# Decoder layer: self-attention, cross-attention, expert-choice routing and mixture-of-experts feed-forward

A Trainium2 kernel in raw Bass, and a series of changes to it. Each change is traced through the code, then its result is given.

The kernel runs a transformer decoder layer in phases: self-attention, cross-attention, routing and experts. Each phase gives every engine its own program in a block, and semaphores order the engines; `wait_apart` also orders Pool instructions among themselves. Attention goes over 16 units of 8 batch rows in a software pipeline, where Vector and Pool normalize and spread operands for the next unit while the current one is computed. Routing finds a probability threshold for each expert in 15 rounds: Vector, Pool and Scalar count the hits of three candidates into `cntx`, TensorE sums the counts over each expert's partitions into `ps_c`, and Vector updates `thrx`. The experts phase moves 128-row tiles through a ring of 12 row buffers and scatters the results to the output.

## The inputs

The reference program's inputs, by name, type and shape:

~~~text
x: float32 [128, 64, 128]
ctx_1024: float32 [128, 64, 128]
mask_1x1xSxS2_ik0: int32 [1, 1, 64, 64]
L0_attn_Wq: float32 [128, 128]
L0_attn_bq: float32 [128]
L0_attn_Wk: float32 [128, 128]
L0_attn_bk: float32 [128]
L0_attn_Wv: float32 [128, 128]
L0_attn_bv: float32 [128]
L0_attn_Wo: float32 [128, 128]
L0_attn_bo: float32 [128]
L0_attn_et_gate: float32 [1, 1, 1]
L0_attn_is_gate: float32 [1, 1, 1]
L0_attn_time_bias: float32 [1, 1, 500]
L0_xattn_wq: float32 [128, 128]
L0_xattn_bq: float32 [128]
L0_xattn_wk: float32 [128, 128]
L0_xattn_bk: float32 [128]
L0_xattn_wv: float32 [128, 128]
L0_xattn_bv: float32 [128]
L0_xattn_wo: float32 [128, 128]
L0_xattn_bo: float32 [128]
L0_ffn_Wg: float32 [128, 8]
L0_ffn_W1: float32 [8, 128, 256]
L0_ffn_W2: float32 [8, 256, 128]
~~~

## The kernel

This version passes the check below. Parts that the changes do not touch are left out, as marked.

~~~python
from contextlib import ExitStack
import concourse.bass as bass
from concourse import mybir
F32 = mybir.dt.float32
BF16 = mybir.dt.bfloat16
I32 = mybir.dt.int32
ALU = mybir.AluOpType
ACT = mybir.ActivationFunctionType
AX = mybir.AxisListType
P = 128
B, T, D = 128, 64, 128
H, HD = 16, 8
C = P // 32
G = H // C
NPAIR = C // 2
UB = 8
UNITS = B // UB
UT = UB * T // P
SW = G * T
OW = HD + 1
OB = H * OW
E, FF = 8, 256
TILES = B * T // P
CAP = B * T // E
NT = TILES + E
ROW = D + 4
MEAN, RSTD, WEIGHT, INDEX = range(D, ROW)
BITS = 30
ROUNDS = BITS // 2
RING = 12
EPS = 1e-5
MASKED = -1e30
def known(v):
    return isinstance(v, int)
def wait(eng, sem, value):
    if not known(value) or value > 0:
        eng.wait_ge(sem, value)
def wait_apart(eng, sem, value):
    wait(eng, sem, value)
    if not known(value):
        eng.nop(nofuse=True)
def at_most(value, most):
    return min(value, most) if known(value) else value
def live(n, count):
    return not known(n) or 0 <= n < count
def units(eng, unit):
    unit(-1, 1)
    unit(0, 0)
    unit(1, 1)
    with eng.Fori(1, UNITS // 2 - 1) as k:
        unit(2 * k, 0)
        unit(2 * k + 1, 1)
    unit(UNITS - 2, 0)
    unit(UNITS - 1, 1)
    unit(UNITS, 0)
    unit(UNITS + 1, 1)
NEWTON = 3
def guess_rstd(nc, dve, var, veps, guess, moments_ready, guessed, i):
    dve.wait_ge(moments_ready, UT * (i + 1))
    nc.vector.tensor_scalar(veps, var, EPS, None, ALU.add).then_inc(guessed, 1)
    dve.wait_ge(guessed, 3 * i + 1)
    nc.vector.tensor_scalar(guess.bitcast(I32), veps.bitcast(I32), 1, None, ALU.arith_shift_right).then_inc(guessed, 1)
    dve.wait_ge(guessed, 3 * i + 2)
    nc.vector.tensor_scalar(guess.bitcast(I32), guess.bitcast(I32), -1.0, float(0x5F3759DF), ALU.mult, ALU.add).then_inc(guessed, 1)
def refine_rstd(nc, pool, veps, y, t, guessed, refined, i):
    wait_apart(pool, guessed, 3 * i + 3)
    for k in range(NEWTON):
        done = 4 * NEWTON * i + 4 * k
        if k:
            wait_apart(pool, refined, done)
        nc.gpsimd.tensor_tensor(t, y, y, ALU.mult).then_inc(refined, 1)
        wait_apart(pool, refined, done + 1)
        nc.gpsimd.tensor_tensor(t, t, veps, ALU.mult).then_inc(refined, 1)
        wait_apart(pool, refined, done + 2)
        nc.gpsimd.tensor_scalar(t, t, -0.5, 1.5, ALU.mult, ALU.add).then_inc(refined, 1)
        wait_apart(pool, refined, done + 3)
        nc.gpsimd.tensor_tensor(y, y, t, ALU.mult).then_inc(refined, 1)
def x_of(m, i):
    return m.x[:, bass.ds(i, 1), :, :].rearrange("p o q n -> p (o q) n")
class Memory:
    def __init__(self, nc):
        self.nc = nc
        self.ctx = ExitStack()
    def sb(self, name, shape, dt=F32):
        return self.ctx.enter_context(self.nc.sbuf_tensor(name, shape, dt))
    def ps(self, name, shape, dt=F32):
        return self.ctx.enter_context(self.nc.psum_tensor(name, shape, dt))
    def sem(self, name):
        return self.ctx.enter_context(self.nc.semaphore(name))
def other_rows(jj):
    return slice(64 * (1 - jj), 64 * (1 - jj) + 64)
def lay_table(nc, m, table, laid):
    for u in range(2):
        for jj in range(NPAIR):
            r = other_rows(jj)
            nc.vector.tensor_copy(m.kexp[r, u, :, jj, :, :], table[r, :].unsqueeze(1).unsqueeze(1).broadcast_to([64, UB, G, T]))\
                .then_inc(laid, 1)
def setup(nc, a, m):
    with ExitStack() as stack:
# ... lines 100 to 119 left out
        @block.sync
        def _(sp):
            for out, in_ in first_loads:
                sp.dma_start(out, in_).then_inc(first_loaded, 16)
            for out, in_ in loads:
                sp.dma_start(out, in_).then_inc(loaded, 16)
            sp.wait_ge(first_loaded, 16 * len(first_loads))
            sp.wait_ge(loaded, 16 * len(loads))
        @block.gpsimd
        def _(pool):
            nc.gpsimd.memset(m.qexp[:, :, :, :, :], 0.0).then_inc(zeroed, 1)
            nc.gpsimd.memset(m.vb[:, :, :, :, :, :], 0.0).then_inc(zeroed, 1)
            pool.wait_ge(zeroed, 2)
            for gh in range(2):
                nc.gpsimd.memset(m.vb[64 * gh:64 * gh + 64, :, :, :, gh, HD:OW], 1.0).then_inc(zeroed, 1)
            pool.wait_ge(zeroed, 4)
            nc.gpsimd.memset(m.pad[:, 0:INDEX], 0.0).then_inc(padded, 1)
            nc.gpsimd.memset(m.pad[:, INDEX:ROW].bitcast(I32), B * T).then_inc(padded, 1)
        @block.scalar
        def _(act):
            act.wait_ge(first_loaded, 16 * len(first_loads))
            nc.scalar.activation(m.gates[:, 2:3], m.gates[:, 0:1], ACT.Sigmoid).then_inc(gate, 1)
            act.wait_ge(zeroed, 1)
            for u in range(2):
                for jj in range(NPAIR):
                    r = other_rows(jj)
                    nc.scalar.activation(m.qexp[r, u, :, 2 * jj:2 * jj + 2, :].rearrange("p b c q -> p b (c q)"),
                                         m.dup[r, :].unsqueeze(1).broadcast_to([64, UB, 2 * T]), ACT.Copy).then_inc(laid, 1)
        @block.vector
        def _(dve):
            dve.wait_ge(first_loaded, 16 * len(first_loads))
            nc.vector.memset(m.ones[:, :], 1.0)
            nc.vector.memset(m.onesb[:, :], 1.0)
            nc.vector.tensor_copy(m.beforeb[:, :], m.before[:, :])
            dve.wait_ge(gate, 1)
            nc.vector.tensor_scalar(m.tb[:, :], m.tb[:, :], m.gates[:, 2:3], m.gates[:, 1:2], ALU.mult, ALU.add).then_inc(table, 1)
            dve.wait_ge(table, 1)
            lay_table(nc, m, m.tb, laid)
            dve.wait_ge(loaded, 16 * len(loads))
            nc.vector.tensor_copy(m.maskf[:, :], m.maski[:, :]).then_inc(tmask, 1)
            dve.wait_ge(tmask, 1)
            nc.vector.tensor_scalar(m.maskf[:, :], m.maskf[:, :], 0.0, MASKED, ALU.is_equal, ALU.mult).then_inc(tmask, 1)
            for n in range(2):
                nc.vector.tensor_scalar(m.bkg[:, n, :], m.gmask[:, :], m.bqk[:, n, 1:2], None, ALU.mult).then_inc(tmask, 1)
def attention(nc, a, m, cross):
    n_att = 1 if cross else 0
    pre = "cross_" if cross else "self_"
    with ExitStack() as stack:
# ... lines 168 to 219 left out
        def po_view(pair):
            return po[pair % 2][:, 0:2 * OB].rearrange("p (b h j w) -> p b h j w", b=2, h=H // 2, j=2)
        def turn_context(eng, j, q, moved):
            rows = 64 * j + 16 * q
            for d in range(HD):
                eng.dma_start(m.ctxt[d:P:HD, H // 2 * j:H // 2 * (j + 1), q, :], m.ctx[rows:rows + 16, :, d, :]).then_inc(moved, 16)
        def bank(j):
            return job[j % 2]
        @block.sync
        def _(sp):
            def unit(su, u):
                f, fu = su + 1, 1 - u
                if not live(f, UNITS):
                    return
                if cross:
                    wait(sp, x1_ready, f - 1)
                    sp.dma_start(xin[:, fu, :, :], a["x_rows"][bass.ds(f, 1)].rearrange("o b n -> (o b) n")
                                 .rearrange("b (q n) -> b q n", q=UT)).then_inc(x_loaded[fu], 16)
                    wait(sp, ct_ready, f - 1)
                    sp.dma_start(cin[:, fu, :, :], a["ctx_tiles"][bass.ds(f, 1)].rearrange("o t p n -> (o p) t n"))\
                        .then_inc(c_loaded[fu], 16)
                    if known(f) and f < 2:
                        for q in range(UT if f else UT - 1):
                            turn_context(sp, f, q, ctx_moved[f])
                else:
                    wait(sp, xn_ready, UT * (f - 1))
                    sp.dma_start(xin[:, fu, :, :], a["x_tiles"][bass.ds(f, 1)].rearrange("o t p n -> (o p) t n"))\
                        .then_inc(x_loaded[fu], 16)
            units(sp, unit)
            if not cross:
                sp.dma_start(m.sorted.rearrange("(t p) n -> p t n", p=P), m.pad[:, :].unsqueeze(1).broadcast_to([P, NT, ROW]))\
                    .then_inc(m.filled, 16)
        @block.gpsimd
        def _(pool):
            def unit(su, u):
                f, fu = su + 1, 1 - u
                if not cross:
                    if live(f, UNITS):
                        refine_rstd(nc, pool, veps[:, :], rstd[:, :], newton[:, :], guessed, refined, f)
                        spread_k(f, fu)
                    return
                if live(f, UNITS):
                    if known(f) and f == 0:
                        turn_context(pool, 0, UT - 1, ctx_moved_by_pool)
                        pool.wait_ge(ctx_moved_by_pool, 16 * HD)
                        move_ctx(0)
                    pool.wait_ge(x_loaded[fu], 16 * (pair_of(f) + 1))
                    nc.gpsimd.tensor_tensor(xin[:, fu, :, :], xin[:, fu, :, :], bo_tiles(0), ALU.add).then_inc(x_biased, 1)
                z = f - 3
                if live(z, UNITS):
                    refine_rstd(nc, pool, veps2[:, :], rstd2[:, :], newton2[:, :], guessed2, refined2, z)
                    wait_apart(pool, refined2, 4 * NEWTON * (z + 1))
                    for src, col in ((moments2[:, :, 0], MEAN), (rstd2[:, :], RSTD)):
                        nc.gpsimd.tensor_copy(m.rows[:, bass.ds(z, 1), :, col].rearrange("p o q -> p (o q)"), src).then_inc(kept, 1)
                if live(f, UNITS):
                    refine_rstd(nc, pool, veps[:, :], rstd[:, :], newton[:, :], guessed, refined, f)
                    pool.wait_ge(xn_ready, UT * (f + 1))
                    nc.gpsimd.tensor_tensor(x_of(m, f), x_of(m, f), bo_tiles(1), ALU.add).then_inc(x1_biased, 1)
                    spread_k(f, fu)
                if live(f + 1, UNITS):
                    move_ctx(f + 1)
            def spread_k(f, fu):
                wait_apart(pool, k_copied, f + 1)
                wait_apart(pool, refined, 4 * NEWTON * (f + 1))
                if cross:
                    wait_apart(pool, x1_biased, f + 1)
                for g in range(G):
                    nc.gpsimd.tensor_scalar(m.kexp[64:128, fu, :, 1, g, :], kt[64:128, :].rearrange("p (b k) -> p b k", b=UB),
                                            m.gmask[64:128, g:g + 1], m.bkg[64:128, n_att, g:g + 1], ALU.mult, ALU.add)\
                        .then_inc(k_ready_by_pool, 1)
                wait_apart(pool, k_ready_by_pool, G * (f + 1))
            def move_ctx(f):
                if known(f) and f == 0:
                    pool.wait_ge(ctx_moved[0], 16 * HD * (UT - 1))
                if known(f) and f == 2:
                    pool.wait_ge(ctx_moved[1], 16 * HD * UT)
                wait(pool, y_ready, f)
                nc.gpsimd.tensor_copy(yctx[:, :, :], m.ctxt[:, bass.ds(f, 1), :, :].rearrange("p o q b -> p (o q) b"))\
                    .then_inc(y_copied, 1)
            def bo_tiles(n):
                return m.bo_row[:, n, :].unsqueeze(1).broadcast_to([P, UT, D])
            def pair_of(f):
                if known(f):
                    return f // 2
                return pairs[0]
            pairs = [None]
            unit(-1, 1)
            unit(0, 0)
            unit(1, 1)
            with pool.Fori(1, UNITS // 2 - 1) as k:
                pairs[0] = k
                unit(2 * k, 0)
                pairs[0] = k + 1
                unit(2 * k + 1, 1)
# ... lines 314 to 318 left out
        def _(pe):
            def scores(n, c, su, u):
# ... lines 321 to 323 left out
                if c == 0:
                    wait(pe, q_ready, su + 1)
                    wait(pe, k_ready, G * (su + 1))
                    wait(pe, k_ready_by_pool, G * (su + 1))
                    if cross and known(su) and su == 0:
                        pe.wait_ge(laid, 2 * NPAIR)
# ... lines 330 to 333 left out
            def turn(n, c):
                if not live(n, B):
                    return
                wait(pe, probs_ready, n + 1)
                wait(pe, turned_copied, n - 1)
                for i in range(4):
                    last = nc.tensor.transpose(pt[c % 2][:, i, :], sh[:, c % 4, P * i:P * i + P], m.ident[:, :])
                last.then_inc(turned, 1)
# ... lines 342 to 356 left out
            def turn_tiles(out, tiles, sem_):
                for t in range(UT):
                    last = nc.tensor.transpose(out[:, P * t:P * t + P], tiles[:, t, :], m.ident[:, :])
                last.then_inc(sem_, 1)
            def turn_x(f, fu, j):
                pe.wait_ge(xn_ready, UT * (f + 1))
                turn_tiles(bank(j), xn, xt_ready)
            def project_q(f, fu, j):
                pe.wait_ge(xt_copied, f + 1)
                nc.tensor.matmul(bank(j)[:, :], wq, xnt[:, :], start=True, stop=True).then_inc(q_done, 1)
            def project_k(f, fu, j):
                pe.wait_ge(ct_copied if cross else xt_copied, f + 1)
                if cross:
                    pe.wait_ge(xt_copied, f + 1)
                nc.tensor.matmul(bank(j)[:, :], wk, kvt[:, :], start=True, stop=True).then_inc(k_done, 1)
            def project_v(f, fu, j):
                pe.wait_ge(q_ready, f + 1)
                for gh in range(2):
                    w = wv.rearrange("p (gp g c) -> p gp g c", g=2, c=C * HD)[:, :, gh, :]
                    for b in range(UB):
                        last = nc.tensor.matmul(bank(j)[64 * gh:64 * gh + 64, T * b:T * b + T].rearrange("p (g c) -> p g c", g=G // 2),
                                                kvt[:, T * b:T * b + T], w, start=True, stop=True)
                last.then_inc(v_done, 1)
# ... lines 380 to 392 left out
            def cross_front(f, fu, c):
                if live(f, UNITS):
# ... lines 395 to 401 left out
                    if c == 1:
                        wait(pe, v_ready, 2 * f)
                        wait(pe, o_added, f - 2)
                        pe.wait_ge(c_loaded[fu], 16 * ((f // 2 if known(f) else pair[0]) + 1))
                        turn_tiles(bank(1), cin[:, fu, :, :], ct_ready)
                    if c == 3:
# ... lines 408 to 448 left out
            def unit(su, u):
                f, fu = su + 1, 1 - u
                for c in range(UB):
                    n = UB * su + c
                    scores(n, c, su, u)
                    turn(n - 2, (c - 2) % 8)
                    c3 = (c - 3) % 8
                    values(n - 3, c3, u if c >= 3 else fu, su if c >= 3 else su - 1)
                    (cross_front if cross else self_front)(f, fu, c)
# ... lines 458 to 470 left out
        def _(act):
            def unit(su, u):
                f, fu = su + 1, 1 - u
                for c in range(UB):
                    n = UB * su + c
                    if live(f, UNITS):
                        if cross and c == 2:
                            act.wait_ge(ct_ready, f + 1)
                            nc.scalar.activation(ct[:, :], bank(1)[:, :], ACT.Copy).then_inc(ct_copied, 1)
                        if c == (4 if cross else 3):
                            act.wait_ge(xt_ready, f + 1)
                            if cross:
                                wait(act, k_ready, G * f)
                                wait(act, k_ready_by_pool, G * f)
                                nc.scalar.activation(xnt[:, :].rearrange("p (b q) -> p q b", q=UT),
                                                     bank(2)[:, :].rearrange("p (q b) -> p q b", q=UT), ACT.Copy).then_inc(xt_copied, 1)
                            else:
                                nc.scalar.activation(xnt[:, :], bank(0)[:, :], ACT.Copy).then_inc(xt_copied, 1)
                        if c == 5:
                            act.wait_ge(k_done, f + 1)
                            if cross:
                                act.wait_ge(q_done, f + 1)
                            wait(act, k_ready, G * f)
                            wait(act, k_ready_by_pool, G * f)
                            nc.scalar.activation(kt[:, :], bank(4 if cross else 2)[:, :], ACT.Copy).then_inc(k_copied, 1)
                        for g in {5: (0,), 6: (1, 2), 7: (3,)}.get(c, ()):
                            act.wait_ge(k_copied, f + 1)
                            nc.scalar.activation(m.kexp[0:64, fu, :, 0, g, :], kt[0:64, :].rearrange("p (b k) -> p b k", b=UB), ACT.Identity,
                                                 bias=m.bkg[0:64, n_att, g:g + 1], scale=m.gmask[0:64, g:g + 1]).then_inc(k_ready, 1)
                    if cross and c == 6 and live(f - 3, UNITS):
                        wait(act, xn2_turned, f - 2)
                        wait(act, logits_ready, f - 3)
                        nc.scalar.activation(xn2t[:, :], bank(6)[:, :], ACT.Copy).then_inc(xn2_copied, 1)
                    if cross and c == 7 and live(f - 2, UNITS):
                        wait(act, c2_turned, f - 1)
                        wait(act, o_ready, f - 2)
                        for j in range(2):
                            for bp in range(2):
                                nc.scalar.activation(c2t[64 * j:64 * j + 64, :, bp, :],
                                                     bank(6)[64 * bp:64 * bp + 64, :].rearrange(
                                                         "p (b j q) -> p b j q", j=2, q=T)[:, :, j, :],
                                                     ACT.Copy).then_inc(c2_copied, 1)
                    if live(n - 2, B):
                        wait(act, turned, n - 1)
                        wait(act, out_ready, n - 3)
                        nc.scalar.activation(pts[:, c % 2, :, :], pt[c % 2][:, :, :], ACT.Copy).then_inc(turned_copied, 1)
                    if live(n, B):
                        wait(act, shifted, n + 1)
                        nc.scalar.activation(sh[:, c % 4, :], sh[:, c % 4, :], ACT.Exp).then_inc(probs_ready, 1)
            units(act, unit)
        @block.vector
        def _(dve):
            def x_tiles(f, fu):
                if cross:
                    return [x_of(m, f)[:, t, :] for t in range(UT)]
                return [xin[:, fu, t, :] for t in range(UT)]
            def moments_x(f, fu):
                src = x_tiles(f, fu)
                for t in range(UT):
                    nc.vector.bn_stats(stats[:, t, :], src[t]).then_inc(stats_ready, 1)
                for t in range(UT):
                    wait_apart(dve, stats_ready, UT * f + t + 1)
                    nc.vector.bn_aggr(moments[:, t, :], stats[:, t, :]).then_inc(moments_ready, 1)
                guess_rstd(nc, dve, moments[:, :, 1], veps[:, :], rstd[:, :], moments_ready, guessed, f)
            def norm_x(f, fu):
                dve.wait_ge(refined, 4 * NEWTON * (f + 1))
                wait(dve, xt_ready, f)
                src = x_tiles(f, fu)
                for t in range(UT):
                    nc.vector.tensor_scalar(xn[:, t, :], src[t], moments[:, t, 0:1], rstd[:, t:t + 1], ALU.subtract, ALU.mult)\
                        .then_inc(xn_ready, 1)
            def spread_q(f, fu, j):
                dve.wait_ge(q_done, f + 1)
                for c in range(C):
                    r = slice(32 * c, 32 * c + 32)
                    nc.vector.tensor_scalar(m.qexp[r, fu, :, c, :], bank(j)[r, :].rearrange("p (b q) -> p b q", b=UB),
                                            m.bqk[r, n_att, 0:1], HD ** -0.5, ALU.add, ALU.mult)\
                        .then_inc(*((q_ready, 1) if c == C - 1 else (q_part, 1)))
            q_part = sem("q_part")
            def spread_v(f, fu, j):
                dve.wait_ge(v_done, f + 1)
                for gh in range(2):
                    r = slice(64 * gh, 64 * gh + 64)
                    view = lambda t: t.rearrange("p (x c d) -> p x c d", c=C, d=HD)
                    out = m.vb[r, fu, :, :, gh, 0:HD].rearrange("p (x j) c d -> p x (j c) d", j=NPAIR)
                    nc.vector.tensor_tensor(out, view(bank(j)[r, :]), view(m.bv[r, n_att, :]), ALU.add).then_inc(v_ready, 1)
            def late(f, c):
# ... lines 558 to 569 left out
                if c == 3:
                    wait(dve, refined2, 4 * NEWTON * (z + 1))
                    wait(dve, xn2_turned, z)
                    for t in range(UT):
# ... lines 574 to 579 left out
            def front(f, fu, c):
# ... lines 581 to 595 left out
                else:
                    if c == 0:
                        dve.wait_ge(x_loaded[fu], 16 * (f // 2 + 1 if known(f) else pair[0] + 1))
                        moments_x(f, fu)
                    if c == 2:
# ... lines 601 to 616 left out
            def normalize(n, c, su, u):
# ... lines 618 to 622 left out
                o = po_view(c // 2)
                nc.vector.reciprocal(rec[:, :, :, :], o[:, :, :, :, HD]).then_inc(recip_ready, 1)
                dve.wait_ge(recip_ready, pairs_done)
                for j in range(2):
# ... lines 627 to 635 left out
            def add_out(f, fu, c):
                if cross and c == 7 and live(f - 2, UNITS):
                    wait(dve, o_ready, f - 1)
                    wait(dve, x1_biased, f - 1)
                    row = x_of(m, f - 2)
                    nc.vector.tensor_tensor(row, bank(7)[:, :].rearrange("p (q n) -> p q n", q=UT), row, ALU.add).then_inc(o_added, 1)
            pair = [None]
            def unit(su, u):
                f, fu = su + 1, 1 - u
                for c in range(UB):
                    n = UB * su + c
                    front(f, fu, c)
                    late(f, c)
                    shift(n, c)
                    if (c - 4) % 2 == 1:
                        normalize(n - 4, (c - 4) % 8, su if c >= 4 else su - 1, u if c >= 4 else fu)
                    add_out(f, fu, c)
# ... lines 653 to 665 left out
            unit(UNITS + 1, 1)
def routing(nc, a, m):
    with ExitStack() as stack:
        s = Memory(nc)
        stack.enter_context(s.ctx)
        tables = s.sem("tables")
        exp_ready, counts_ready, counted, step = (s.sem(n) for n in ("exp_ready", "counts_ready", "counted", "step"))
        shifted_logits, probs_moved, thr_back, hot_ready, counted_hot = (
            s.sem(n) for n in ("shifted_logits", "probs_moved", "thr_back", "hot_ready", "counted_hot"))
        probs_done, thr_done, rows_done, slots_done, scattered = (
            s.sem(n) for n in ("probs_done", "thr_done", "rows_done", "slots_done", "scattered"))
        ps_c = s.ps("ps_c", [P, 2, E * UNITS])
        ps_n = s.ps("ps_n", [P, 512])
        ps_w = s.ps("ps_w", [P, E, TILES])
        ps_s = s.ps("ps_s", [P, E, TILES])
        lg = m.lg
        prx = s.sb("prx", [P, CAP // 2])
        hitx = s.sb("hitx", [P, CAP // 2])
        hitp, hita = (s.sb(n, [P, CAP // 2]) for n in ("hitp", "hita"))
        thrx = s.sb("thrx", [P, 1])
        candx, cntx, reached = (s.sb(n, [P, 3]) for n in ("candx", "cntx", "reached"))
        flagx = s.sb("flagx", [P, 3], I32)
        levels = s.sb("levels", [P, 3 * ROUNDS], I32)
        thr_rows = s.sb("thr_rows", [P, P])
        cands_ready, third_found, third_counted = (s.sem(n) for n in ("cands_ready", "third_found", "third_counted"))
        same = s.sb("same", [P, P])
        within = s.sb("within", [P, E, TILES])
        hot = s.sb("hot", [P, E, TILES])
        hotb = s.sb("hotb", [P, E, TILES], BF16)
        carry = s.sb("carry", [P, E, TILES])
        upto = s.sb("upto", [P, E, TILES])
        used = s.sb("used", [P, E])
        usedi = s.sb("usedi", [P, E], I32)
        ends = s.sb("ends", [P, E])
        starts = s.sb("starts", [P, E])
        ones8 = s.sb("ones8", [P, E])
        slots = s.sb("slots", [P, TILES], I32)
        tau = s.sb("tau", [P, NT])
        index = s.sb("index", [P, TILES], I32)
# ... lines 705 to 723 left out
        taken = s.sb("taken", [P, TILES, E])
        carryt = s.sb("carryt", [P, TILES, E])
        block = stack.enter_context(nc.Block())
        @block.sync
        def _(sp):
            sp.dma_start(same[:, :], a["same_expert"]).then_inc(tables, 16)
            sp.dma_start(tau[:, :], a["tile_numbers"].partition_broadcast(P)).then_inc(tables, 16)
            sp.dma_start(index[:, :], a["token_index"]).then_inc(tables, 16)
            sp.dma_start(levels[:, :], a["threshold_levels"].partition_broadcast(P)).then_inc(tables, 16)
            sp.wait_ge(probs_done, 1)
            for e in range(E):
                sp.dma_start(prx[16 * e:16 * e + 16, :], pr[:, e, :]).then_inc(probs_moved, 16)
            sp.wait_ge(tables, 16 * 4)
        @block.gpsimd
        def _(pool):
            pool.wait_ge(probs_moved, 16 * E)
            for i in range(ROUNDS):
                pool.wait_ge(cands_ready, i + 1)
                nc.gpsimd.tensor_scalar(hitp[:, :], prx[:, :], candx[:, 2:3], None, ALU.is_ge).then_inc(third_found, 1)
            pool.wait_ge(slots_done, 1)
            pool.wait_ge(rows_done, 2)
            pool.wait_ge(m.filled, 16)
            for t in range(TILES):
                nc.gpsimd.indirect_dma_start(m.sorted, bass.IndirectOffsetOnAxis(ap=slots[:, t:t + 1], axis=0),
                                             m.rows[:, t // UT, t % UT, :], None).then_inc(scattered, 16)
            pool.wait_ge(scattered, 16 * TILES)
        @block.tensor
        def _(pe):
            pe.wait_ge(tables, 16 * 4)
            def count(i):
                pe.wait_ge(counts_ready, i + 1)
                pe.wait_ge(third_counted, i + 1)
                nc.tensor.matmul(ps_c[:, 0, 0:3], same[:, :], cntx[:, :], start=True, stop=True).then_inc(counted, 1)
            for i in range(ROUNDS):
                count(i)
            pe.wait_ge(thr_done, 1)
            nc.tensor.transpose(ps_n[:, 0:P], thr_rows[:, :], m.ident[:, :]).then_inc(thr_back, 1)
            pe.wait_ge(counts_ready, ROUNDS + 1)
            nc.tensor.matmul(ps_c[:, 0, 0:E], m.ones[:, :], cnt[:, :], start=True, stop=True).then_inc(counted, 1)
            pe.wait_ge(counts_ready, ROUNDS + 2)
            rows = tierow[:, :, :].rearrange("p e h -> p (e h)")
            nc.tensor.matmul(ps_c[:, 0, :], m.beforeb[:, :], rows, start=True, stop=True)
            nc.tensor.matmul(ps_c[:, 1, :], m.onesb[:, :], rows, start=True, stop=True).then_inc(counted, 1)
            pe.wait_ge(hot_ready, 1)
            nc.tensor.matmul(ps_w[:, :, :], m.beforeb[:, :], hotb[:, :, :], start=True, stop=True).then_inc(counted_hot, 1)
            nc.tensor.matmul(ps_s[:, :, :], m.onesb[:, :], hotb[:, :, :], start=True, stop=True).then_inc(counted_hot, 1)
        @block.scalar
        def _(act):
            act.wait_ge(shifted_logits, 1)
            nc.scalar.activation(lg[:, :, :], lg[:, :, :], ACT.Exp).then_inc(exp_ready, 1)
            for i in range(ROUNDS):
                act.wait_ge(third_found, i + 1)
                if i:
                    act.wait_ge(third_counted, i)
                nc.scalar.activation(hita[:, :], hitp[:, :], ACT.Copy, accum_out=cntx[:, 2:3]).then_inc(third_counted, 1)
        @block.vector
        def _(dve):
            done = [0]
            def then(ins):
                done[0] += 1
                ins.then_inc(step, 1)
                dve.wait_ge(step, done[0])
            wide = lambda t: t.unsqueeze(2).broadcast_to([P, TILES, E])
            per_expert = lambda t: t[:, :].unsqueeze(2).broadcast_to([P, E, TILES])
            per_token = lambda t: t[:, :].unsqueeze(1).broadcast_to([P, E, TILES])
            then(nc.vector.tensor_reduce(red[:, :], lg[:, :, :], AX.X, ALU.max))
            nc.vector.tensor_tensor(lg[:, :, :], lg[:, :, :], wide(red[:, :]), ALU.subtract).then_inc(shifted_logits, 1)
            dve.wait_ge(exp_ready, 1)
            then(nc.vector.tensor_reduce(red[:, :], lg[:, :, :], AX.X, ALU.add))
            then(nc.vector.reciprocal(red[:, :], red[:, :]))
            nc.vector.tensor_tensor(pr[:, :, :].rearrange("p e t -> p t e"), lg[:, :, :], wide(red[:, :]), ALU.mult).then_inc(probs_done, 1)
            then(nc.vector.memset(thrx[:, :], 0.0))
            for ones_but_first in (carry, carryu, carryt):
                then(nc.vector.memset(ones_but_first[:, :, :], 1.0))
                then(nc.vector.memset(ones_but_first[:, :, 0:1], 0.0))
            then(nc.vector.memset(ones8[:, :], 1.0))
            then(nc.vector.memset(key[:, :, :], -1.0))
            dve.wait_ge(tables, 16 * 4)
            nc.vector.tensor_copy(m.rows[:, :, :, INDEX].rearrange("p u q -> p (u q)").bitcast(I32), index[:, :]).then_inc(rows_done, 1)
            dve.wait_ge(probs_moved, 16 * E)
            for i in range(ROUNDS):
                nc.vector.tensor_tensor(candx[:, :].bitcast(I32), levels[:, 3 * i:3 * i + 3], thrx[:, :].bitcast(I32).broadcast_to([P, 3]),
                                        ALU.bitwise_or).then_inc(cands_ready, 1)
                dve.wait_ge(cands_ready, i + 1)
                then(nc.vector.tensor_scalar(hitx[:, :], prx[:, :], candx[:, 0:1], None, ALU.is_ge, ALU.add, accum_out=cntx[:, 0:1]))
                nc.vector.tensor_scalar(hitx[:, :], prx[:, :], candx[:, 1:2], None, ALU.is_ge, ALU.add, accum_out=cntx[:, 1:2])\
                    .then_inc(counts_ready, 1)
                then(nc.vector.tensor_copy(reached[:, :], thrx[:, :].broadcast_to([P, 3])))
                dve.wait_ge(counted, i + 1)
                then(nc.vector.tensor_scalar(flagx[:, :], ps_c[:, 0, 0:3], float(CAP), None, ALU.is_ge))
                then(nc.vector.copy_predicated(reached[:, :], flagx[:, :], candx[:, :]))
                then(nc.vector.tensor_reduce(thrx[:, :], reached[:, :], AX.X, ALU.max))
            nc.vector.tensor_copy(thr_rows[:, :], thrx[:, :].broadcast_to([P, P])).then_inc(thr_done, 1)
            dve.wait_ge(thr_back, 1)
            then(nc.vector.tensor_copy(thr[:, :], ps_n[:, 0:P:P // E]))
            then(nc.vector.tensor_tensor(above[:, :, :], pr[:, :, :], per_expert(thr), ALU.is_gt))
            nc.vector.tensor_reduce(cnt[:, :], above[:, :, :], AX.X, ALU.add).then_inc(counts_ready, 1)
            dve.wait_ge(counted, ROUNDS + 1)
            then(nc.vector.tensor_scalar(want[:, :], ps_c[:, 0, 0:E], -1.0, float(CAP), ALU.mult, ALU.add))
            then(nc.vector.tensor_tensor(tie[:, :, :], pr[:, :, :], per_expert(thr), ALU.is_equal))
            by_parity = lambda t: t[:, :, :].rearrange("p e (h j) -> p e j h", j=2)
            of_tile = lambda t, q: t[:, :, :].rearrange("p e (j h q) -> p e j h q", j=2, q=UT)[:, :, :, :, q]
            by_unit = lambda t: t[:, :, :].rearrange("p e (h q) -> p e h q", q=UT)
            then(nc.vector.tensor_reduce(base[:, :, :], by_unit(tie), AX.X, ALU.add))
            nc.vector.tensor_copy(by_parity(tierow), base[:, :, :].rearrange("p e (j h) -> p e j h", j=2)).then_inc(counts_ready, 1)
            dve.wait_ge(counted, ROUNDS + 2)
            in_unit = ps_c[:, 0, :].rearrange("p (e h) -> p e h", e=E)
            of_unit = ps_c[:, 1, :].rearrange("p (e h) -> p e h", e=E)
# ... lines 832 to 872 left out
def experts(nc, a, m, out):
    with ExitStack() as stack:
# ... lines 875 to 894 left out
        def steps(eng, step, lag):
            for c in range(RING):
                step(c, c, 0)
            with eng.Fori(1, NT // RING) as k:
                for c in range(RING):
                    step(RING * k + c, c, k)
            for c in range(lag):
                step(NT + c, c, NT // RING)
        @block.sync
        def _(sp):
            sp.dma_start(w1[:, :, :], a["w1"]).then_inc(w_loaded, 16)
            sp.dma_start(w2[:, :, :, :], a["w2"]).then_inc(w_loaded, 16)
            def load(n, c, k):
                wait(sp, scattered[c], 16 * k)
                sp.dma_start(row[:, c, :], m.sorted[bass.ds(P * n, P), :]).then_inc(row_loaded[c], 16)
            steps(sp, load, 0)
        @block.tensor
        def _(pe):
            pe.wait_ge(w_loaded, 32)
            weights = {}
            w1_flat = w1[:, :, :].rearrange("p e n -> p (e n)")
            w2_flat = w2[:, :, :, :].rearrange("p e f n -> p (e f n)")
            def weights_of(i):
                return pe.value_load(m.tile_weights[0:1, bass.ds(i, 1)], min_val=0, max_val=(E - 1) * FF)
            def step(n, c, k):
                if live(n, NT):
                    wait(pe, xn_ready, n + 1)
                    nc.tensor.transpose(px[c % 2][:, :], xn[:, c % 2, :], m.ident[:, :]).then_inc(xt_ready, 1)
                i = n - 4
                if live(i, NT):
                    if c < 4:
                        weights[c - 4] = weights_of(i)
                    wait(pe, ht_copied, i + 1)
                    for f in range(2):
                        last = nc.tensor.matmul(py[c % 2][:, :], ht[:, c % 2, f, :],
                                                w2_flat[:, D * f:][:, bass.ds(weights[c - 4], D)], start=(f == 0), stop=(f == 1))
                    last.then_inc(y_ready, 1)
                i = n - 1
                if live(i, NT):
                    if c == 0:
                        weights[-1] = weights_of(i)
                    wait(pe, xt_copied, i + 1)
                    nc.tensor.matmul(ph[(c - 1) % 2][:, :], xt[:, (c - 1) % 2, :], w1_flat[:, bass.ds(weights[c - 1], FF)],
                                     start=True, stop=True).then_inc(h_ready, 1)
                i = n - 2
                if live(i, NT):
                    wait(pe, gelu_ready, i + 1)
                    for f in range(2):
                        last = nc.tensor.transpose(pg[c % 2][:, f, :], hs[:, c % 2, P * f:P * f + P], m.ident[:, :])
                    last.then_inc(turned, 1)
                if live(n, NT) and c < RING - 1:
                    weights[c] = weights_of(n)
            steps(pe, step, 4)
        @block.scalar
        def _(act):
            def step(n, c, k):
                if live(n, NT):
                    wait(act, xt_ready, n + 1)
                    wait(act, h_ready, n - 1)
                    nc.scalar.activation(xt[:, c % 2, :], px[c % 2][:, :], ACT.Copy).then_inc(xt_copied, 1)
                i = n - 1
                if live(i, NT):
                    wait(act, h_ready, i + 1)
                    wait(act, turned, i - 1)
                    nc.scalar.activation(hs[:, (c - 1) % 2, :], ph[(c - 1) % 2][:, :], ACT.Gelu).then_inc(gelu_ready, 1)
            steps(act, step, 1)
        @block.vector
        def _(dve):
            def step(n, c, k):
                if live(n, NT):
                    dve.wait_ge(row_loaded[c], 16 * (k + 1))
                    wait(dve, xt_copied, n - 1)
                    nc.vector.tensor_scalar(xn[:, c % 2, :], row[:, c, 0:D], row[:, c, MEAN:MEAN + 1], row[:, c, RSTD:RSTD + 1],
                                            ALU.subtract, ALU.mult).then_inc(xn_ready, 1)
                i, at = n - 5, (c - 5) % RING
                if live(i, NT):
                    wait(dve, y_ready, i + 1)
                    wait(dve, scattered[at], 16 * (k if c >= 5 else k - 1))
                    nc.vector.scalar_tensor_tensor(out=orow[:, at, :], in0=py[(c - 5) % 2][:, :], scalar=row[:, at, WEIGHT:WEIGHT + 1],
                                                   in1=row[:, at, 0:D], op0=ALU.mult, op1=ALU.add).then_inc(o_ready, 1)
                i = n - 3
                if live(i, NT):
                    wait(dve, turned, i + 1)
                    wait(dve, y_ready, i - 1)
                    nc.vector.tensor_copy(ht[:, (c - 3) % 2, :, :], pg[(c - 3) % 2][:, :, :]).then_inc(ht_copied, 1)
            steps(dve, step, 5)
        @block.gpsimd
        def _(pool):
            def scatter(n, c, k):
                wait_apart(pool, o_ready, n + 1)
                nc.gpsimd.indirect_dma_start(out, bass.IndirectOffsetOnAxis(ap=row[:, c, INDEX:ROW].bitcast(I32), axis=0),
                                             orow[:, c, :], None, bounds_check=B * T - 1, oob_is_err=False).then_inc(scattered[c], 16)
            steps(pool, scatter, 0)
            for c in range(RING):
                pool.wait_ge(scattered[c], 16 * (NT // RING))
def decoder_layer(nc, a, out):
    m = Memory(nc)
    sorted_rows = nc.dram_tensor("sorted_rows", (NT * P, ROW), F32, kind="Internal").ap()
# ... lines 993 to 1032 left out
def kernel(**inputs):
# ... lines 1034 to 1045 left out
    arrays = {
# ... lines 1047 to 1049 left out
        "consts": np.stack([np.eye(P, dtype=np.float32), np.tile(dup, (2, 2)),
# ... lines 1051 to 1067 left out
    for p, up in ((at, "W"), (xa, "w")):
        weights += [w[p + up + "q"].T[:, by_class], w[p + up + "k"].T[:, by_class], w[p + up + "v"].T]
        biases += [w[p + "bq"][by_class], w[p + "bk"][by_class]]
        value_biases.append(np.tile(w[p + "bv"].reshape(G // 2, 2, C * HD).transpose(1, 0, 2).reshape(2, -1), (1, UB)))
# ... lines 1072 to 1076 left out
    aps = {k: nc.dram_tensor(k + "_dram", v.shape, mybir.dt.from_np(v.dtype), kind="ExternalInput").ap() for k, v in arrays.items()}
    out = nc.dram_tensor("out_dram", (B * T, D), F32, kind="ExternalOutput").ap()
# ... lines 1079 to 1082 left out
~~~

## The check

Each version is built for the chip and then run in the instruction-level simulator with its race detector on. The run must end, and the outputs must be finite and agree with the reference within bounds. A version can fail by a data race (a PSUM bank conflict among them), a semaphore race, a deadlock, NaN or inf, wrong values, a read of memory that it has not written, or a refusal by the build. The simulator fills memory that was never written with NaN and refuses most reads of bytes that still belong to an earlier tile.

## Change 1, to the kernel above

~~~diff
--- before.py
+++ after.py
@@ -27,6 +27,7 @@
 MEAN, RSTD, WEIGHT, INDEX = range(D, ROW)
 BITS = 30
 ROUNDS = BITS // 2
+SHARE = CAP // 4
 RING = 12
 EPS = 1e-5
 MASKED = -1e30
@@ -681,9 +682,10 @@
         lg = m.lg
         prx = s.sb("prx", [P, CAP // 2])
         hitx = s.sb("hitx", [P, CAP // 2])
-        hitp, hita = (s.sb(n, [P, CAP // 2]) for n in ("hitp", "hita"))
+        hitp, hita = (s.sb(n, [P, CAP // 2 - SHARE]) for n in ("hitp", "hita"))
         thrx = s.sb("thrx", [P, 1])
-        candx, cntx, reached = (s.sb(n, [P, 3]) for n in ("candx", "cntx", "reached"))
+        candx, reached = (s.sb(n, [P, 3]) for n in ("candx", "reached"))
+        cntx = s.sb("cntx", [P, 4])
         flagx = s.sb("flagx", [P, 3], I32)
         levels = s.sb("levels", [P, 3 * ROUNDS], I32)
         thr_rows = s.sb("thr_rows", [P, P])
@@ -739,7 +741,7 @@
             pool.wait_ge(probs_moved, 16 * E)
             for i in range(ROUNDS):
                 pool.wait_ge(cands_ready, i + 1)
-                nc.gpsimd.tensor_scalar(hitp[:, :], prx[:, :], candx[:, 2:3], None, ALU.is_ge).then_inc(third_found, 1)
+                nc.gpsimd.tensor_scalar(hitp[:, :], prx[:, SHARE:], candx[:, 2:3], None, ALU.is_ge).then_inc(third_found, 1)
             pool.wait_ge(slots_done, 1)
             pool.wait_ge(rows_done, 2)
             pool.wait_ge(m.filled, 16)
@@ -753,7 +755,8 @@
             def count(i):
                 pe.wait_ge(counts_ready, i + 1)
                 pe.wait_ge(third_counted, i + 1)
-                nc.tensor.matmul(ps_c[:, 0, 0:3], same[:, :], cntx[:, :], start=True, stop=True).then_inc(counted, 1)
+                nc.tensor.matmul(ps_c[:, 0, 0:3], same[:, :], cntx[:, 0:3], start=True, stop=False)
+                nc.tensor.matmul(ps_c[:, 0, 2:3], same[:, :], cntx[:, 3:4], start=False, stop=True).then_inc(counted, 1)
             for i in range(ROUNDS):
                 count(i)
             pe.wait_ge(thr_done, 1)
@@ -775,7 +778,7 @@
                 act.wait_ge(third_found, i + 1)
                 if i:
                     act.wait_ge(third_counted, i)
-                nc.scalar.activation(hita[:, :], hitp[:, :], ACT.Copy, accum_out=cntx[:, 2:3]).then_inc(third_counted, 1)
+                nc.scalar.activation(hita[:, :], hitp[:, :], ACT.Copy, accum_out=cntx[:, 3:4]).then_inc(third_counted, 1)
         @block.vector
         def _(dve):
             done = [0]
~~~

The change has Pool and Scalar count the third candidate over `prx[:, SHARE:]` only, puts that count in a fourth column of `cntx`, and adds it to column 2 of `ps_c` by a second matmul. Two things are to be checked: whether every column of `cntx` that `count` reads has been written by then, and whether the `start=False` matmul adds to the first matmul's column 2.

`count(i)` reads columns 0 to 2 through `cntx[:, 0:3]` and column 3 through `cntx[:, 3:4]`. In the loop over `ROUNDS`, Vector writes `cntx[:, 0:1]` and `cntx[:, 1:2]`, and Scalar's `accum_out` now writes `cntx[:, 3:4]`. `counts_ready` and `third_counted` cover these three columns. Column 2 was Scalar's and has lost its writer. Vector goes beyond round 0 only after `dve.wait_ge(counted, i + 1)`, so nothing later in its program can fill the column before `count(0)`. The first matmul of round 0 therefore reads bytes that still belong to an earlier tile, and the simulator refuses the read. A chip would sum whatever the column held.

At `ps_c`, the `start=True` matmul sets the written-bits of columns 0 to 2. The Trainium skill's PSUM page states that a later matmul without the clearing flag adds where the bit is set, so column 2 would accumulate. A second fault remains: Pool counts 256 of 512 columns, and the third candidate's hits in `prx[:, 0:256]` are counted nowhere. That would spoil the sum and the thresholds taken from it, which come after the refused read.

Verdict: it reads memory that it has not written, or goes out of bounds.

Result: the version read memory that it had not written, or went out of bounds.

~~~text
RuntimeError: Attempt to read data for sbuf tensor cntx (id: 75) accessed memory that's potentially conflicting with
  - ctxt (line 86, 
~~~

## Change 2, to the kernel above

~~~diff
--- before.py
+++ after.py
@@ -27,6 +27,7 @@
 MEAN, RSTD, WEIGHT, INDEX = range(D, ROW)
 BITS = 30
 ROUNDS = BITS // 2
+SHARE = CAP // 4
 RING = 12
 EPS = 1e-5
 MASKED = -1e30
@@ -681,9 +682,10 @@
         lg = m.lg
         prx = s.sb("prx", [P, CAP // 2])
         hitx = s.sb("hitx", [P, CAP // 2])
-        hitp, hita = (s.sb(n, [P, CAP // 2]) for n in ("hitp", "hita"))
+        hitp, hita = (s.sb(n, [P, CAP // 2 - SHARE]) for n in ("hitp", "hita"))
         thrx = s.sb("thrx", [P, 1])
-        candx, cntx, reached = (s.sb(n, [P, 3]) for n in ("candx", "cntx", "reached"))
+        candx, reached = (s.sb(n, [P, 3]) for n in ("candx", "reached"))
+        cntx = s.sb("cntx", [P, 4])
         flagx = s.sb("flagx", [P, 3], I32)
         levels = s.sb("levels", [P, 3 * ROUNDS], I32)
         thr_rows = s.sb("thr_rows", [P, P])
@@ -739,7 +741,7 @@
             pool.wait_ge(probs_moved, 16 * E)
             for i in range(ROUNDS):
                 pool.wait_ge(cands_ready, i + 1)
-                nc.gpsimd.tensor_scalar(hitp[:, :], prx[:, :], candx[:, 2:3], None, ALU.is_ge).then_inc(third_found, 1)
+                nc.gpsimd.tensor_scalar(hitp[:, :], prx[:, SHARE:], candx[:, 2:3], None, ALU.is_ge).then_inc(third_found, 1)
             pool.wait_ge(slots_done, 1)
             pool.wait_ge(rows_done, 2)
             pool.wait_ge(m.filled, 16)
@@ -753,7 +755,8 @@
             def count(i):
                 pe.wait_ge(counts_ready, i + 1)
                 pe.wait_ge(third_counted, i + 1)
-                nc.tensor.matmul(ps_c[:, 0, 0:3], same[:, :], cntx[:, :], start=True, stop=True).then_inc(counted, 1)
+                nc.tensor.matmul(ps_c[:, 0, 0:3], same[:, :], cntx[:, 0:3], start=True, stop=False)
+                nc.tensor.matmul(ps_c[:, 0, 2:3], same[:, :], cntx[:, 3:4], start=False, stop=True).then_inc(counted, 1)
             for i in range(ROUNDS):
                 count(i)
             pe.wait_ge(thr_done, 1)
@@ -775,7 +778,7 @@
                 act.wait_ge(third_found, i + 1)
                 if i:
                     act.wait_ge(third_counted, i)
-                nc.scalar.activation(hita[:, :], hitp[:, :], ACT.Copy, accum_out=cntx[:, 2:3]).then_inc(third_counted, 1)
+                nc.scalar.activation(hita[:, :], hitp[:, :], ACT.Copy, accum_out=cntx[:, 3:4]).then_inc(third_counted, 1)
         @block.vector
         def _(dve):
             done = [0]
@@ -806,7 +809,8 @@
                                         ALU.bitwise_or).then_inc(cands_ready, 1)
                 dve.wait_ge(cands_ready, i + 1)
                 then(nc.vector.tensor_scalar(hitx[:, :], prx[:, :], candx[:, 0:1], None, ALU.is_ge, ALU.add, accum_out=cntx[:, 0:1]))
-                nc.vector.tensor_scalar(hitx[:, :], prx[:, :], candx[:, 1:2], None, ALU.is_ge, ALU.add, accum_out=cntx[:, 1:2])\
+                then(nc.vector.tensor_scalar(hitx[:, :], prx[:, :], candx[:, 1:2], None, ALU.is_ge, ALU.add, accum_out=cntx[:, 1:2]))
+                nc.vector.tensor_scalar(hitx[:, 0:SHARE], prx[:, 0:SHARE], candx[:, 2:3], None, ALU.is_ge, ALU.add, accum_out=cntx[:, 2:3])\
                     .then_inc(counts_ready, 1)
                 then(nc.vector.tensor_copy(reached[:, :], thrx[:, :].broadcast_to([P, 3])))
                 dve.wait_ge(counted, i + 1)
~~~

The change divides the third candidate's count between Vector, over `prx[:, 0:SHARE]`, and Pool with Scalar, over the rest, and sums the two `cntx` columns in `ps_c` by a second matmul. Two things are to be checked: whether the `start=False` matmul adds to column 2 of `ps_c`, and whether `counts_ready` and `third_counted` together cover all four columns of `cntx` in each round.

The first matmul writes `ps_c[:, 0, 0:3]` on 128 partitions with `start=True`, and the second writes column 2 with `start=False`. The Trainium skill's PSUM page states that the first clears the bank's written-bits and sets those of its own columns, and that the second adds where the bit is set. Column 2 thus becomes the hits in `prx[:, 0:256]` plus those in `prx[:, 256:512]`, each of 512 columns once. Matmuls complete in program order and only the second raises `counted`, so `flagx` is computed from the finished sum.

Vector's counts into columns 0 and 1 each pass through `then`, which waits for completion. The count into column 2 follows and alone raises `counts_ready` to i + 1, so that value covers three columns. Scalar's write to column 3 raises `third_counted` to i + 1, and `count(i)` waits for both. Vector begins the next round past `counted` at i + 1; Pool follows `cands_ready` and Scalar follows `third_found`, so no column is overwritten before both matmuls have read it. `counts_ready` still gains one per round.

Verdict: it passes the check.

Result: the version passed the check.

## Change 3, on top of change 2

~~~diff
--- before.py
+++ after.py
@@ -778,7 +778,7 @@
                 act.wait_ge(third_found, i + 1)
                 if i:
                     act.wait_ge(third_counted, i)
-                nc.scalar.activation(hita[:, :], hitp[:, :], ACT.Copy, accum_out=cntx[:, 3:4]).then_inc(third_counted, 1)
+                nc.scalar.activation(hita[:, :], hitp[:, :], ACT.Copy, accum_out=cntx[:, 2:3]).then_inc(third_counted, 1)
         @block.vector
         def _(dve):
             done = [0]
~~~

The change moves the `accum_out` of the Scalar activation in `routing` from `cntx[:, 3:4]` to `cntx[:, 2:3]`. Two things are to be checked: whether the Scalar and Vector writes to `cntx[:, 2:3]` are ordered within a round and leave the value that `count` needs, and whether `cntx[:, 3:4]` holds a written value when the second matmul reads it.

Vector raises `cands_ready` to i + 1 and then counts into columns 0, 1 and 2 of `cntx`, the last with `accum_out=cntx[:, 2:3]`. The same increment releases Pool, whose `third_found` releases Scalar, and Scalar's activation now writes `cntx[:, 2:3]` as well. Before its count into column 2, Vector waits in the round only on `cands_ready` and `step`, both raised by Vector itself. Scalar waits on `third_found` and, after round 0, on its own `third_counted`. Vector's earlier wait on `exp_ready` covers only the activation before the loop.

In round 0 the two engines thus write the same element of every partition with nothing between them, which is a data race. Neither order would leave the third candidate's count over all 512 columns: each write is the count over one half of 512 columns, and the later one replaces the earlier.

The second matmul still reads `cntx[:, 3:4]`, whose writer in the version it starts from was the moved `accum_out`. This unwritten column is a second fault. `count(0)` needs `counts_ready` at 1, which Vector's racing write itself raises, so the race is met first.

Verdict: it fails with a data race.

Result: the version failed with a data race.

~~~text
RaceCondition: Single-core race (core 0)
WRITE(cntx) without proper synchronization with prior op WRITE(cntx) which is Activation instruction #807, but this WRITE is only synchronized with Activation instructions through #806.
Prior Instruction I-6484 : ACT Activation wait:S[third_found]>=1 out=[dt.float32@hita_set:[[256, 128], [1, 256]], dt.float32@cntx_set+2:[[4, 128], [1, 1]]] in=[dt.float32@hitp_set:[[256, 128], [1, 256]], 0, 1, 0] func=ActivationFunctionType.Copy  update:S[third_counted]++1
[cut]
~~~
